# A change to a kernel

A Trainium2 kernel in raw Bass. Each change is traced through the code before it is run; then its result is given, and at the end why.

## The inputs

From the reference program:

~~~python
kernel_name = 'mk_gnn_ffn_d1_gnn_r64_27c195'
_drawn_inputs = setup_inputs
def setup_inputs(seed: int=0):
    np.random.seed(seed)
    _w = jnp.asarray
    def _rec_inputs():
        import jax
        import jax.numpy as jnp
        _gk = jax.random.key(seed)
        x = -0.0003713 + 1 * jax.random.normal(jax.random.fold_in(_gk, 1), (50000, 256), jnp.float32)
        src = jax.random.randint(jax.random.fold_in(_gk, 2), (25000,), 0, 50000, jnp.int32)
        dst = jax.random.randint(jax.random.fold_in(_gk, 3), (25000,), 0, 50000, jnp.int32)
        _o = jnp.argsort(dst, stable=True)
        src = src[_o]
        dst = dst[_o]
        edge_weight = 0.00107675 + 0.999702 * jax.random.normal(jax.random.fold_in(_gk, 12), (25000,), jnp.float32)
        return (x, src, dst, edge_weight)
    x, src, dst, edge_weight = _rec_inputs()
    def _L0_gnn_setup():
        import jax, jax.numpy as jnp
        import numpy as np
        N = 50000
        NNZ = 12500
        D = 256
        key = jax.random.key(seed)
        k1, k2, k3, k4 = jax.random.split(key, 4)
        m = jax.random.normal(k1, (N, D), dtype=jnp.float32)
        row = jnp.sort(jax.random.randint(k2, (NNZ,), 0, N))
        col = jax.random.randint(k3, (NNZ,), 0, N)
        vals = jax.random.normal(k4, (NNZ,), dtype=jnp.float32)
        return {'m': m, 'row': row, 'col': col, 'vals': vals}
    _L0_gnn_all = _L0_gnn_setup()
    _L0_gnn_in = {k: v for k, v in _L0_gnn_all.items() if k in ()}
    del _L0_gnn_all
    def _L0_ffn_setup():
        import math
        import jax, jax.numpy as jnp
        import numpy as np
        CAPACITY_FACTOR = 1.25
        key = jax.random.key(seed)
        ks = jax.random.split(key, 5)
        B, L, D, F, E = (8, 128, 256, 1024, 8)
        h = jax.random.normal(ks[0], (B, L, D), dtype=jnp.float32)
        gate_w = jax.random.normal(ks[1], (D, E), dtype=jnp.float32) * 0.02
        gate_b = jnp.zeros((E,), dtype=jnp.float32)
        w1 = jax.random.normal(ks[2], (E, D, F), dtype=jnp.float32) * (1.0 / math.sqrt(D))
        b1 = jnp.zeros((E, F), dtype=jnp.float32)
        w2 = jax.random.normal(ks[3], (E, F, D), dtype=jnp.float32) * (1.0 / math.sqrt(F))
        b2 = jnp.zeros((E, D), dtype=jnp.float32)
        return {'h': h, 'gate_w': gate_w, 'gate_b': gate_b, 'w1': w1, 'b1': b1, 'w2': w2, 'b2': b2}
    _L0_ffn_all = _L0_ffn_setup()
    _L0_ffn_in = {k: v for k, v in _L0_ffn_all.items() if k in ('gate_w', 'gate_b', 'w1', 'b1', 'w2', 'b2')}
    del _L0_ffn_all
    return {'x': x, 'src': src, 'dst': dst, 'edge_weight': edge_weight, 'L0_ffn_gate_w': _L0_ffn_in['gate_w'], 'L0_ffn_gate_b': _L0_ffn_in['gate_b'], 'L0_ffn_w1': _L0_ffn_in['w1'], 'L0_ffn_b1': _L0_ffn_in['b1'], 'L0_ffn_w2': _L0_ffn_in['w2'], 'L0_ffn_b2': _L0_ffn_in['b2']}
def setup_inputs(seed=0):
    import zlib
    import numpy as np
    out = dict(_drawn_inputs(seed))
    spreads = {'L0_ffn_gate_b': (0.0, 0.1), 'L0_ffn_b1': (0.0, 0.742), 'L0_ffn_b2': (0.0, 0.524)}
    factors = {}
    for name, (base, spread) in spreads.items():
        noise = np.random.default_rng([zlib.crc32(name.encode()), seed]).standard_normal(out[name].shape)
        drawn = base * np.exp(spread * noise) if base else spread * noise
        out[name] = jnp.asarray(drawn.astype(out[name].dtype))
    for name, factor in factors.items():
        out[name] = (out[name] * factor).astype(out[name].dtype)
    return out
~~~

## The kernel

This version passes the check below. Parts that the changes do not touch are left out, as marked.

~~~python
import math
from contextlib import ExitStack
import concourse.bass as bass
from concourse import mybir
ALU = mybir.AluOpType
ACT = mybir.ActivationFunctionType
AX = mybir.AxisListType
F32 = mybir.dt.float32
F32R = mybir.dt.float32r
F16 = mybir.dt.float16
I32 = mybir.dt.int32
U8 = mybir.dt.uint8
P = 128
G = 8
STEP = G * P
EPS = 1e-5
# ... lines 17 to 23 stand in the diff
    def inc(self):
        self.n += 1
        return 1
    def now(self):
        return self.base + self.n
HOLD = 6
INPUTS = 3
def steps(eng, total, unroll, body):
    for r in range(unroll):
        body(0, r)
    with eng.Fori(1, total // unroll) as i:
        for r in range(unroll):
            body(i, r)
    for r in range(total % unroll):
        body(total // unroll, r)
def edge_and_constants(nc, ctx, t):
    x, src, dst, weight = t["x"], t["src"], t["dst"], t["weight"]
    agg = t["agg"]
    N, D = x.shape
    M = src.shape[0]
    S = -(-M // STEP)
    LAST = S - 1
    REPEATED = S * STEP - M
    assert REPEATED < STEP and LAST % HOLD == 0
    def base_of(i, r):
        return M - STEP if (isinstance(i, int) and HOLD * i + r == LAST) else i * (HOLD * STEP) + r * STEP
    def sb(name, shape, dt):
        return ctx.enter_context(nc.sbuf_tensor(name, shape, dt))
    def sem(name):
        return ctx.enter_context(nc.semaphore(name))
# ... lines 54 to 63 left out
    earlier = sb("earlier", [P, 2, G, P], F16)
    stats = sb("e_stats", [P, G, 6], F32)
    mv = sb("e_mv", [P, 2, G, 2], F32)
    std = sb("e_std", [P, 2, G], F32)
    rstd = sb("e_rstd", [P, 2, G], F32)
    offset = sb("e_offset", [P, 2, G], F32)
# ... lines 70 to 74 left out
    shift = sb("shift", [P, G], F32)
    target = sb("target", [P, HOLD, G], I32)
    ones, before, ident, eps = t["ones"], t["before"], t["ident"], t["eps"]
    ps_sum = ctx.enter_context(nc.psum_tensor("ps_sum", [P, G, D], F32))
    ps_cnt = ctx.enter_context(nc.psum_tensor("ps_cnt", [P, 512], F32))
    weights_loaded = sem("weights_loaded")
    set_up = sem("set_up")
    pool_set = sem("pool_set")
# ... lines 83 to 87 left out
    stats_ready = sem("e_stats_ready")
    std_ready = sem("e_std_ready")
# ... lines 90 to 96 left out
    step = sem("e_step")
    BANKS = G * D // 512
    PER_BANK = G // BANKS
    AHEAD = HOLD - 1
    turn = lambda i, r: (HOLD // INPUTS) * i + r // INPUTS
# ... lines 102 to 105 left out
    with nc.Block() as block:
        @block.sync
        def _(sp):
            def load(i, r):
                s, h = HOLD * i + r, r % INPUTS
                if not (isinstance(i, int) and s < INPUTS):
                    sp.wait_ge(edge_done, s + 1 - INPUTS)
                b = base_of(i, r)
                sp.dma_start(dst_col[:, h, :], row_view(dst[bass.ds(b, STEP)])).then_inc(idx_loaded[h], 16)
                sp.dma_start(src_col[:, h, :], row_view(src[bass.ds(b, STEP)])).then_inc(idx_loaded[h], 16)
                sp.dma_start(w_col[:, h, :], row_view(weight[bass.ds(b, STEP)])).then_inc(idx_loaded[h], 16)
                sp.dma_start(src_row[:, h, :], src[bass.ds(b, STEP)].partition_broadcast(P))\
                    .then_inc(idx_loaded[h], 16)
            steps(sp, S, HOLD, load)
            w1, w2, raw = t["w1"], t["w2"], t["raw"]
            WF = raw.shape[1] // 2
# ... lines 122 to 195 left out
            def body(i, r):
                s, h, q = HOLD * i + r, r % 2, r % INPUTS
                zero(i)
                act.wait_ge(stats_ready, s + 1)
                act.activation(std[:, h, :], mv[:, h, :, 1], ACT.Sqrt, bias=eps[:, 0:1]).then_inc(std_ready, 1)
                zero(i)
                act.wait_ge(scale_ready, s + 1)
                if not (isinstance(i, int) and s < 2):
                    act.wait_ge(msg_ready, s - 1)
                for c in range(G):
                    last = act.activation(norm16[:, h, c, :], rows[:, q, c, :], ACT.Identity,
                                          bias=offset[:, h, c:c + 1], scale=rstd[:, h, c:c + 1])
                last.then_inc(norm_done, 1)
                if not (isinstance(i, int) and i == 0):
                    act.wait_ge(added[r], 16 * G * i)
                for b in range(BANKS):
                    zero(i)
                    act.wait_ge(summed, BANKS * s + b + 1)
                    part = slice(b * PER_BANK, (b + 1) * PER_BANK)
                    act.activation(sums[:, r, part, :], ps_sum[:, part, :], ACT.Copy).then_inc(sums_out, 1)
# ... lines 216 to 218 left out
        def _(v):
# ... lines 220 to 225 left out
            SET, PER = 1, 6
# ... lines 227 to 231 left out
            def body(i, r):
# ... lines 233 to 248 left out
                if isinstance(i, int) and s == LAST and REPEATED:
                    assert REPEATED % G == 0
                    v.wait_ge(step, n.now())
                    v.memset(w32[0:REPEATED // G, h, :], 0.0).then_inc(step, 1)
                    n.base += 1
                if not (isinstance(i, int) and s < 2):
                    v.wait_ge(summed, BANKS * (s - 1))
                masks(h, q, range(G // 2))
                v.wait_ge(std_ready, s + 1)
                v.reciprocal(rstd[:, h, :], std[:, h, :]).then_inc(step, n.inc())
                masks(h, q, range(G // 2, G // 2 + 1))
                v.wait_ge(step, n.now())
                v.scalar_tensor_tensor(out=offset[:, h, :], in0=mv[:, h, :, 0], scalar=-1.0, in1=rstd[:, h, :],
                                       op0=ALU.mult, op1=ALU.mult).then_inc(scale_ready, 1)
                masks(h, q, range(G // 2 + 1, G)).then_inc(step, n.inc())
                v.wait_ge(step, n.now())
                for c in range(G):
                    last = v.tensor_tensor(earlier[:, h, c, :],
                                           same[:, h, c, :].rearrange("j (p a) -> j a p", a=G)[:, c, :],
                                           before[:], ALU.mult)
                last.then_inc(masks_ready, 1)
                v.wait_ge(norm_done, s + 1)
                for c in range(G):
                    last = v.tensor_scalar(msg[:, h, c, :], norm16[:, h, c, :], w32[:, h, c:c + 1], None, ALU.mult)
                last.then_inc(msg_ready, 1)
                v.wait_ge(counted, s + 1)
                v.scalar_tensor_tensor(out=shift[:], in0=ps_cnt[:, 0:G], scalar=0.5, in1=shift[:],
                                       op0=ALU.is_gt, op1=ALU.mult).then_inc(step, n.inc())
                v.wait_ge(step, n.now())
                if not (isinstance(i, int) and i == 0):
                    v.wait_ge(added[r], 16 * G * i)
                v.tensor_tensor(target[:, r, :], shift[:], srcf[:, h, :], ALU.add).then_inc(edge_done, 1)
# ... lines 281 to 283 left out
        def _(pe):
            def body(i, r):
# ... lines 286 to 288 left out
                if not (isinstance(i, int) and s == 0):
                    pe.wait_ge(edge_done, s)
                for c in range(G):
                    for b in range(c):
                        pe.matmul(ps_cnt[:, c:c + 1], seen(b, c), ones[:, 0:1], start=(b == 0), stop=False)
                    last = pe.matmul(ps_cnt[:, c:c + 1], earlier[:, h, c, :], ones[:, 0:1],
                                     start=(c == 0), stop=True)
                last.then_inc(counted, 1)
                pe.wait_ge(msg_ready, s + 1)
                for k in range(BANKS):
                    if not (isinstance(i, int) and s == 0):
                        pe.wait_ge(sums_out, BANKS * (s - 1) + k + 1)
                    for c in range(k * PER_BANK, (k + 1) * PER_BANK):
                        for b in range(G):
                            last = pe.matmul(ps_sum[:, c, :], seen(b, c), msg[:, h, b, :],
                                             start=(b == 0), stop=(b == G - 1))
                    last.then_inc(summed, 1)
            steps(pe, S, HOLD, body)
def route_tokens(nc, ctx, t):
    x, agg, slots, out = t["x"], t["agg"], t["slots"], t["out"]
    gate_w, gate_b = t["gate_w"], t["gate_b"]
    N, D = x.shape
# ... lines 311 to 386 stand in the diff
    gated = sem("gated")
    hot_ready = sem("hot_ready")
    ranked = sem("ranked")
    slot_ready = sem("slot_ready")
# ... lines 391 to 399 stand in the diff
            sp.dma_start(gw[:], gate_w.rearrange("(k p) e -> p k e", p=P)).then_inc(consts, 16)
# ... lines 401 to 441 stand in the diff
            pool.affine_select(out=fresh[:], in_=fresh[:], compare_op=ALU.is_ge, fill=0.0, base=-REPEATED,
# ... lines 443 to 450 stand in the diff
                        out=slots[:, :], out_offset=bass.IndirectOffsetOnAxis(ap=slot_i[:, r, g:g + 1], axis=0),
                        in_=rec[:, r, g, :], in_offset=None, bounds_check=E * QUEUE - 1, oob_is_err=False,
                    ).then_inc(sent[r], 16)
            steps(pool, S, RING, body)
            for r in range(RING):
# ... lines 456 to 668 stand in the diff
            v.scalar_tensor_tensor(out=halves[:], in0=halves[:], scalar=2.0, in1=count[:],
                                   op0=ALU.add, op1=ALU.subtract).then_inc(step, n.inc())
# ... lines 671 to 689 stand in the diff
            v.tensor_copy(half_unit[:], wholes[:])
# ... lines 691 to 698 stand in the diff
    first_unit, first_row, first_blank = t["first_unit"], t["first_row"], t["first_blank"]
    half_unit, half_row = t["half_unit"], t["half_row"]
    E, D, F = w1.shape
    N = out.shape[0]
    W = slots.shape[1]
    QUEUE, UNIT, UMAX = t["QUEUE"], t["UNIT"], t["UMAX"]
    KD, KF = D // P, F // P
    SUB = UNIT // P
    WF = KD * F
    assert KF * D == WF and E >= 6 and E % 2 == 0
    BLANK = UNIT + UNIT // 2
    HUGE = 1e4
    LEAD, KEEP = 2, 4
    def sb(name, shape, dt):
        return ctx.enter_context(nc.sbuf_tensor(name, shape, dt))
    def sem(name):
        return ctx.enter_context(nc.semaphore(name))
    raw, whi, wlo = t["raw"], t["whi"], t["wlo"]
# ... lines 717 to 719 left out
    b2b = sb("b2b", [P, E, D], F32)
    b2e = sb("b2e", [P, D], F32)
    rec = sb("u_rec", [P, SUB, W], F32)
    own = sb("own_rec", [P, 2, SUB, W], F32)
    x1 = sb("u_x1", [P, SUB, D], F32)
    keep = sb("keep", [P, KEEP, SUB, D], F32)
    blank = sb("blank", [P, BLANK // P, W], F32)
    token = sb("u_token", [P, SUB], I32)
# ... lines 728 to 740 left out
    ident = t["ident"]
    ps_T = ctx.enter_context(nc.psum_tensor("u_T", [P, KD, UNIT], F32))
    ps_H = ctx.enter_context(nc.psum_tensor("u_H", [P, 2, UNIT], F32))
    ps_Y = ctx.enter_context(nc.psum_tensor("u_Y", [P, SUB, 512], F32))
# ... lines 745 to 754 left out
    split = sem("split")
# ... lines 756 to 762 left out
    turned = sem("u_turned")
# ... lines 764 to 772 left out
    kept = sem("u_kept")
    step = sem("u_step")
# ... lines 775 to 795 left out
    with nc.Block() as block:
# ... lines 797 to 805 left out
            def load(u, row):
                sp.dma_start(rec[:], slots[bass.ds(row, UNIT), :].rearrange("(s p) w -> p s w", p=P))\
                    .then_inc(rec_loaded, 16)
# ... lines 809 to 850 left out
            pool.sem_inc(split, SEED["split"])
# ... lines 852 to 894 left out
            act.sem_inc(kept, SEED["kept"])
# ... lines 896 to 929 left out
        def _(v):
# ... lines 931 to 938 left out
            PER = 6
            def normalise(u):
                v.wait_ge(gathered, 16 * SUB * (u + 1))
                v.tensor_copy(own[:, u % 2], rec[:])
                if not isinstance(u, int):
                    v.wait_ge(turned, u)
                for s in range(SUB):
                    last = v.tensor_scalar(hn[:, s, :], x1[:, s, :], rec[:, s, MEAN:MEAN + 1],
                                           rec[:, s, RSTD:RSTD + 1], ALU.subtract, ALU.mult)
                last.then_inc(hn_ready, 1)
# ... lines 949 to 1037 left out
    N, D = x.shape
    E = gate_w.shape[1]
    C = max(1, math.ceil(CAPACITY_FACTOR * N / E))
    UNIT = 4 * P
    UMAX = -(-C // UNIT)
    QUEUE = (UMAX + 1) * UNIT
# ... lines 1044 to 1047 left out
    t["agg"] = nc.dram_tensor("agg", (AGG, D), F16, kind="Internal").ap()
    t["slots"] = nc.dram_tensor("slots", (E * QUEUE, W), F32, kind="Internal").ap()
    with ExitStack() as outer:
        t["ident"] = outer.enter_context(nc.sbuf_tensor("ident", [P, P], F32))
        t["before"] = outer.enter_context(nc.sbuf_tensor("before", [P, P], F16))
        t["ones"] = outer.enter_context(nc.sbuf_tensor("ones", [P, P], F16))
        t["eps"] = outer.enter_context(nc.sbuf_tensor("eps", [P, 1], F32))
# ... lines 1055 to 1058 left out
        t["raw"] = outer.enter_context(nc.sbuf_tensor("raw", [P, 2 * WF], F32))
        with ExitStack() as ctx:
            edge_and_constants(nc, ctx, t)
        t["whi"] = outer.enter_context(nc.sbuf_tensor("whi", [P, 2, 2 * WF], F32R))
        t["wlo"] = outer.enter_context(nc.sbuf_tensor("wlo", [P, 2, 2 * WF], F32R))
# ... lines 1064 to 1083 left out
~~~

## The check

Each version is built for the chip and then run in the instruction-level simulator with its race detector on. The run must end, and the outputs must be finite and agree with the reference within bounds. A version can fail by a data race, a semaphore race, a deadlock, NaN or inf, wrong values, a read of memory that it has not written, or a refusal by the build. The simulator fills memory that was never written with NaN and refuses most reads of bytes that still belong to an earlier tile.

## Change 1, to the kernel above

~~~diff
--- before.py
+++ after.py
@@ -17,7 +17,8 @@
 CAPACITY_FACTOR = 1.25
 FLAG = float(1 << 20)
 MEAN, RSTD, TOKEN, LOGIT = 0, 1, 2, 3
-RING = 4
+RING = 8
+AGGS = 4
 class Count:
     def __init__(self, base):
         self.base, self.n = base, 0
@@ -311,76 +312,82 @@
     E = gate_w.shape[1]
     KD = D // P
     W = slots.shape[1]
-    C, QUEUE = t["C"], t["QUEUE"]
+    C, QUEUE, UNIT, UMAX = t["C"], t["QUEUE"], t["UNIT"], t["UMAX"]
     S = -(-N // STEP)
     LAST = S - 1
     REPEATED = S * STEP - N
-    assert LAST % RING == 0
+    assert LAST % RING == 0 and RING % AGGS == 0 and S // RING >= 2
     def base_of(i, r):
         s = RING * i + r
         return N - STEP if (isinstance(i, int) and s == LAST) else i * (RING * STEP) + r * STEP
+    def before_of(i, r, back):
+        return (i, r - back) if r >= back else (i - 1, r - back + RING)
     def sb(name, shape, dt):
         return ctx.enter_context(nc.sbuf_tensor(name, shape, dt))
     def sem(name):
         return ctx.enter_context(nc.semaphore(name))
-    xt = sb("xt", [P, 2, G, D], F32)
-    at = sb("at", [P, 2, G, D], F16)
     x1 = sb("x1", [P, RING, G, D], F32)
+    at = sb("at", [P, AGGS, G, D], F16)
     rec = sb("rec", [P, RING, G, W], F32)
     h = sb("h", [P, 2, G, D], F32)
     hT = sb("hT", [P, G * KD, P], F32)
     gw = sb("gw", [P, KD, E], F32)
     gb = sb("gb", [P, E], F32)
+    ident16 = sb("ident16", [P, P], F16)
     stats = sb("t_stats", [P, G, 6], F32)
-    mv = sb("t_mv", [P, 2, G, 2], F32)
     std = sb("t_std", [P, 2, G], F32)
     shift = sb("t_shift", [P, 2, G], F32)
     token_i = sb("token_i", [P, G], I32)
-    token = sb("token", [P, G], F32)
+    token = sb("token", [P, 2, G], F32)
+    stride = sb("stride", [P, 1], F32)
+    repeat = sb("repeat", [P, 1], F32)
     expert_i = sb("expert_i", [P, E], I32)
     expert = sb("expert", [P, E], F32)
     prefer = sb("prefer", [P, E], F32)
-    limit = sb("limit", [P, E], F32)
     fresh = sb("fresh", [P, G], F16)
+    stale = sb("stale", [P, G], F32)
     upto = sb("upto", [P, P], F16)
-    lg = sb("lg", [P, G, E], F32)
     cand = sb("cand", [P, G, E], F32)
     top = sb("top", [P, G], F32)
-    best = sb("best", [P, G], F32)
+    best = sb("best", [P, 2, G], F32)
     hot = sb("hot", [P, 2, G, E], F16)
     place = sb("place", [P, 2, G + 1, E], F32)
-    kept_hot = sb("kept_hot", [P, G, E], F32)
     own = sb("own", [P, G, E], F32)
-    kept = sb("kept", [P, G], F32)
     where = sb("where", [P, G], F32)
+    full = sb("full", [P, G], F32)
     slot_i = sb("slot_i", [P, RING, G], I32)
     ones, before, ident, eps = t["ones"], t["before"], t["ident"], t["eps"]
-    ps_T = ctx.enter_context(nc.psum_tensor("ps_T", [P, G * KD, P], F32))
+    ps_A = ctx.enter_context(nc.psum_tensor("ps_A", [P, G, D], F32))
+    ps_T = ctx.enter_context(nc.psum_tensor("ps_T", [P, 2, 4, P], F32))
     ps_L = ctx.enter_context(nc.psum_tensor("ps_L", [P, 512], F32))
     ps_R = ctx.enter_context(nc.psum_tensor("ps_R", [P, 512], F32))
-    logits = ps_L[:, 0:G * E].rearrange("p (g e) -> p g e", g=G)
-    ranks = ps_R[:, 0:(G + 1) * E].rearrange("p (g e) -> p g e", g=G + 1)
-    bound_i = sb("bound_i", [1, E, t["UMAX"]], I32)
+    logits = ps_L[:, 0:2 * G * E].rearrange("p (b g e) -> p b g e", b=2, g=G)
+    ranks = ps_R[:, 0:2 * (G + 1) * E].rearrange("p (b g e) -> p b g e", b=2, g=G + 1)
+    bound_i = sb("bound_i", [1, E, UMAX], I32)
     filled = sb("filled", [1, E], F32)
     queued = sb("queued", [1, E], F32)
-    over = sb("over", [1, E, t["UMAX"]], F32)
+    over = sb("over", [1, E, UMAX], F32)
+    beyond = sb("beyond", [1, E, UMAX], F32)
     count = sb("count", [1, E], F32)
+    wholes = sb("wholes", [1, E], F32)
+    halves = sb("halves", [1, E], F32)
     begin = sb("begin", [1, E + 1], F32)
     offset = sb("offset", [1, E], F32)
-    beyond = sb("beyond", [1, E, t["UMAX"]], F32)
-    wholes = sb("wholes", [1, E], F32)
-    halves = sb("halves", [1, E], F32)
     half_at = sb("half_at", [1, E], F32)
     first_unit, first_row, first_blank = t["first_unit"], t["first_row"], t["first_blank"]
     half_unit, half_row = t["half_unit"], t["half_row"]
     consts = sem("t_consts")
     split = sem("t_split")
     pool_set = sem("t_pool_set")
-    loaded = [sem(f"t_loaded{r}") for r in range(2)]
+    vector_set = sem("t_vector_set")
+    x_loaded = [sem(f"x_loaded{r}") for r in range(RING)]
+    agg_loaded = [sem(f"agg_loaded{r}") for r in range(AGGS)]
+    agg_up = sem("agg_up")
     x1_ready = sem("x1_ready")
     stats_ready = sem("t_stats_ready")
     std_ready = sem("t_std_ready")
     norm_ready = sem("norm_ready")
+    token_next = sem("token_next")
     h_ready = sem("h_ready")
     turned = sem("turned")
     hT_ready = sem("hT_ready")
@@ -391,9 +398,12 @@
     out_written = [sem(f"out_written{r}") for r in range(RING)]
     sent = [sem(f"sent{r}") for r in range(RING)]
     step = sem("t_step")
-    step_b = sem("t_step_b")
+    scaled = sem("t_scaled")
+    chosen = sem("t_chosen")
+    placed = sem("t_placed")
     BANKS = G * KD * P // 512
     PER_BANK = G * KD // BANKS
+    LEAD = 3
     with nc.Block() as block:
         @block.sync
         def _(sp):
@@ -401,41 +411,41 @@
             sp.dma_start(gb[:], gate_b.partition_broadcast(P)).then_inc(consts, 16)
             def load(i, r):
                 s = RING * i + r
-                if not (isinstance(i, int) and s < 2):
-                    sp.wait_ge(x1_ready, s - 1)
                 b = base_of(i, r)
-                sp.dma_start(xt[:, r % 2], x[bass.ds(b, STEP), :].rearrange("(p g) d -> p g d", g=G))\
-                    .then_inc(loaded[r % 2], 16)
-                sp.dma_start(at[:, r % 2], agg[bass.ds(b, STEP), :].rearrange("(p g) d -> p g d", g=G))\
-                    .then_inc(loaded[r % 2], 16)
-            def store(i, r, b):
+                if not (isinstance(i, int) and s < AGGS):
+                    sp.wait_ge(agg_up, s + 1 - AGGS)
+                    sp.nop(nofuse=True)
+                sp.dma_start(at[:, r % AGGS], agg[bass.ds(b, STEP), :].rearrange("(p g) d -> p g d", g=G))\
+                    .then_inc(agg_loaded[r % AGGS], 16)
+                if not (isinstance(i, int) and i == 0):
+                    sp.wait_ge(out_written[r], 16 * i)
+                    sp.nop(nofuse=True)
+                    sp.wait_ge(h_ready, BANKS * (s + 1 - RING))
+                    sp.nop(nofuse=True)
+                sp.dma_start(x1[:, r], x[bass.ds(b, STEP), :].rearrange("(p g) d -> p g d", g=G))\
+                    .then_inc(x_loaded[r], 16)
+            def store(i, r):
                 sp.wait_ge(x1_ready, RING * i + r + 1)
-                sp.dma_start(out[bass.ds(b, STEP), :].rearrange("(p g) d -> p g d", g=G), x1[:, r])\
+                sp.nop(nofuse=True)
+                sp.dma_start(out[bass.ds(base_of(i, r), STEP), :].rearrange("(p g) d -> p g d", g=G), x1[:, r])\
                     .then_inc(out_written[r], 16)
-            load(0, 0)
-            for r in range(1, RING):
-                load(0, r)
-                store(0, r - 1, base_of(0, r - 1))
-            with sp.Fori(1, S // RING) as i:
-                for r in range(RING):
-                    load(i, r)
-                    if r:
-                        store(i, r - 1, base_of(i, r - 1))
-                    else:
-                        store(i - 1, RING - 1, base_of(i - 1, RING - 1))
+            def body(i, r):
+                if not (isinstance(i, int) and RING * i + r < LEAD):
+                    store(*before_of(i, r, LEAD))
+                load(i, r)
+            steps(sp, S, RING, body)
             n = S // RING
-            load(n, 0)
-            store(n - 1, RING - 1, base_of(n - 1, RING - 1))
+            for back in range(LEAD - 1, 0, -1):
+                store(*before_of(n, 0, back))
             sp.wait_ge(out_written[RING - 1], 16 * n)
-            store(n, 0, base_of(n, 0))
+            store(n, 0)
             for r in range(RING):
                 sp.wait_ge(out_written[r], 16 * (n + (r == 0)))
         @block.gpsimd
         def _(pool):
             pool.iota(token_i[:], [[1, G]], base=0, channel_multiplier=G).then_inc(pool_set, 1)
             pool.iota(expert_i[:], [[1, E]], base=0, channel_multiplier=0).then_inc(pool_set, 1)
-            pool.iota(bound_i[:], [[0, E], [t["UNIT"], t["UMAX"]]], base=0, channel_multiplier=0)\
-                .then_inc(pool_set, 1)
+            pool.iota(bound_i[:], [[0, E], [UNIT, UMAX]], base=0, channel_multiplier=0).then_inc(pool_set, 1)
             pool.memset(fresh[:], 1.0).then_inc(pool_set, 1)
             pool.memset(upto[:], 1.0).then_inc(pool_set, 1)
             pool.wait_ge(pool_set, 5)
@@ -443,8 +453,14 @@
                                pattern=[[1, G]], channel_multiplier=G).then_inc(pool_set, 1)
             pool.affine_select(out=upto[:], in_=upto[:], compare_op=ALU.is_ge, fill=0.0, base=0,
                                pattern=[[1, P]], channel_multiplier=-1).then_inc(pool_set, 1)
+            raw, whi, wlo = t["raw"], t["whi"], t["wlo"]
+            pool.tensor_copy(whi[:, 0, :], raw[:]).then_inc(split, 1)
+            pool.wait_ge(split, 1)
+            pool.tensor_tensor(wlo[:, 0, :], raw[:], whi[:, 0, :].bitcast(F32), ALU.subtract).then_inc(split, 1)
             def body(i, r):
-                pool.wait_ge(slot_ready, RING * i + r + 1)
+                s = RING * i + r
+                pool.wait_ge(slot_ready, s + 1)
+                pool.wait_ge(token_next, s + 1)
                 pool.nop(nofuse=True)
                 for g in range(G):
                     pool.indirect_dma_start(
@@ -456,213 +472,250 @@
                 pool.wait_ge(sent[r], 16 * G * (S // RING + (r < S % RING)))
         @block.scalar
         def _(act):
+            act.wait_ge(vector_set, 1)
+            def deviation(i, r):
+                s = RING * i + r
+                act.wait_ge(stats_ready, s + 1)
+                act.activation(std[:, r % 2, :], rec[:, r, :, RSTD], ACT.Sqrt, bias=eps[:, 0:1])\
+                    .then_inc(std_ready, 1)
+            def number(i, r):
+                s = RING * i + r
+                q = r % 2
+                last_step = isinstance(i, int) and s == LAST
+                if not (isinstance(i, int) and i == 0):
+                    act.wait_ge(sent[r], 16 * G * i)
+                if not (isinstance(i, int) and s == 0):
+                    act.wait_ge(token_next, s)
+                act.activation(rec[:, r, :, TOKEN].bitcast(I32), token[:, q, :], ACT.Identity,
+                               bias=repeat[:, 0:1] if last_step else 0.0)
+                act.activation(token[:, 1 - q, :], token[:, q, :], ACT.Identity, bias=stride[:, 0:1])\
+                    .then_inc(token_next, 1)
             def body(i, r):
                 s = RING * i + r
                 q = r % 2
-                act.wait_ge(stats_ready, s + 1)
-                act.activation(std[:, q, :], mv[:, q, :, 1], ACT.Sqrt, bias=eps[:, 0:1]).then_inc(std_ready, 1)
+                number(i, r)
                 act.wait_ge(norm_ready, s + 1)
                 if not (isinstance(i, int) and s < 2):
                     act.wait_ge(turned, BANKS * (s - 1))
                 act.nop(nofuse=True)
+                def normalise(k):
+                    for g in range(k * G // BANKS, (k + 1) * G // BANKS):
+                        last = act.activation(h[:, q, g, :], x1[:, r, g, :], ACT.Identity,
+                                              bias=shift[:, q, g:g + 1], scale=rec[:, r, g, RSTD:RSTD + 1])
+                    last.then_inc(h_ready, 1)
                 def copy(k):
                     if k == 0 and not (isinstance(i, int) and s < 1):
                         act.wait_ge(gated, s)
                     act.wait_ge(turned, BANKS * s + k + 1)
                     part = slice(k * PER_BANK, (k + 1) * PER_BANK)
-                    act.activation(hT[:, part, :], ps_T[:, part, :], ACT.Copy).then_inc(hT_ready, 1)
-                for k in range(BANKS):
-                    for g in range(k * G // BANKS, (k + 1) * G // BANKS):
-                        last = act.activation(h[:, q, g, :], x1[:, r, g, :], ACT.Identity,
-                                              bias=shift[:, q, g:g + 1], scale=rec[:, r, g, RSTD:RSTD + 1])
-                    last.then_inc(h_ready, 1)
-                    if k:
-                        copy(k - 1)
-                copy(BANKS - 1)
+                    act.activation(hT[:, part, :], ps_T[:, k % 2], ACT.Copy).then_inc(hT_ready, 1)
+                normalise(0)
+                normalise(1)
+                copy(0)
+                normalise(2)
+                copy(1)
+                if not (isinstance(i, int) and s == LAST):
+                    deviation(*((i, r + 1) if r + 1 < RING else (i + 1, 0)))
+                normalise(3)
+                copy(2)
+                copy(3)
+            deviation(0, 0)
             steps(act, S, RING, body)
         @block.tensor
         def _(pe):
+            def aggregate(i, r):
+                s = RING * i + r
+                pe.wait_ge(agg_loaded[r % AGGS], 16 * ((RING // AGGS) * i + r // AGGS + 1))
+                if not (isinstance(i, int) and s == 0):
+                    pe.wait_ge(x1_ready, s)
+                for g in range(G):
+                    last = pe.matmul(ps_A[:, g, :], ident16[:], at[:, r % AGGS, g, :], start=True, stop=True)
+                last.then_inc(agg_up, 1)
             def rank(i, r):
                 s = RING * i + r
                 q = r % 2
                 pe.wait_ge(hot_ready, s + 1)
-                if not (isinstance(i, int) and s < 1):
-                    pe.wait_ge(slot_ready, s)
+                if not (isinstance(i, int) and s < 2):
+                    pe.wait_ge(slot_ready, s - 1)
                 for g in range(G):
-                    pe.matmul(ranks[:, 0:g + 1, :], before[:], hot[:, q, g, :].unsqueeze(1).broadcast_to([P, g + 1, E]),
+                    pe.matmul(ranks[:, q, 0:g + 1, :], before[:],
+                              hot[:, q, g, :].unsqueeze(1).broadcast_to([P, g + 1, E]),
                               start=(g == 0), stop=False, skip_group_check=True)
                 for g in range(G - 1):
-                    pe.matmul(ranks[:, g + 1:G, :], upto[:],
+                    pe.matmul(ranks[:, q, g + 1:G, :], upto[:],
                               hot[:, q, g, :].unsqueeze(1).broadcast_to([P, G - 1 - g, E]),
                               start=False, stop=False, skip_group_check=True)
                 for g in range(G):
-                    last = pe.matmul(ranks[:, G, :], ones[:], hot[:, q, g, :],
+                    last = pe.matmul(ranks[:, q, G, :], ones[:], hot[:, q, g, :],
                                      start=False, stop=(g == G - 1), skip_group_check=True)
                 last.then_inc(ranked, 1)
-            def gate(s, k, i):
+            def gate(i, r, k):
+                s = RING * i + r
+                q = r % 2
                 pe.wait_ge(hT_ready, BANKS * s + k + 1)
-                if not (isinstance(i, int) and isinstance(s, int) and s < 1):
-                    pe.wait_ge(hot_ready, s)
-                else:
-                    pe.wait_ge(consts, 32)
+                if k == 0:
+                    if not (isinstance(i, int) and s < 2):
+                        pe.wait_ge(hot_ready, s - 1)
+                    pe.matmul(logits[:, q], ident[:], gb[:].unsqueeze(1).broadcast_to([P, G, E]),
+                              start=True, stop=False, skip_group_check=True)
                 for g in range(k * G // BANKS, (k + 1) * G // BANKS):
                     for kd in range(KD):
-                        last = pe.matmul(logits[:, g, :], hT[:, g * KD + kd, :], gw[:, kd, :],
-                                         start=(kd == 0), stop=(kd == KD - 1))
+                        last = pe.matmul(logits[:, q, g, :], hT[:, g * KD + kd, :], gw[:, kd, :],
+                                         start=False, stop=(kd == KD - 1), skip_group_check=True)
                 if k == BANKS - 1:
                     last.then_inc(gated, 1)
+            def turn(i, r, k):
+                s = RING * i + r
+                q = r % 2
+                pe.wait_ge(h_ready, BANKS * s + k + 1)
+                if not (isinstance(i, int) and s < 1 and k < 2):
+                    pe.wait_ge(hT_ready, BANKS * s + k - 1)
+                for n in range(PER_BANK):
+                    g, kd = divmod(k * PER_BANK + n, KD)
+                    last = pe.transpose(ps_T[:, k % 2, n, :], h[:, q, g, kd * P:(kd + 1) * P], ident[:])
+                last.then_inc(turned, 1)
             def body(i, r):
                 s = RING * i + r
-                q = r % 2
-                for k in range(BANKS):
-                    pe.wait_ge(h_ready, BANKS * s + k + 1)
-                    if not (isinstance(i, int) and s < 1):
-                        pe.wait_ge(hT_ready, BANKS * (s - 1) + k + 1)
-                    for n in range(k * PER_BANK, (k + 1) * PER_BANK):
-                        g, kd = divmod(n, KD)
-                        last = pe.transpose(ps_T[:, n, :], h[:, q, g, kd * P:(kd + 1) * P], ident[:])
-                    last.then_inc(turned, 1)
-                    if k == 1 and not (isinstance(i, int) and s < 1):
-                        rank(*((i, r - 1) if r else (i - 1, RING - 1)))
-                    if k:
-                        gate(s, k - 1, i)
-                gate(s, BANKS - 1, i)
+                if not (isinstance(i, int) and s == LAST):
+                    aggregate(*((i, r + 1) if r + 1 < RING else (i + 1, 0)))
+                turn(i, r, 0)
+                turn(i, r, 1)
+                gate(i, r, 0)
+                turn(i, r, 2)
+                gate(i, r, 1)
+                turn(i, r, 3)
+                gate(i, r, 2)
+                if not (isinstance(i, int) and s == 0):
+                    rank(*before_of(i, r, 1))
+                gate(i, r, 3)
+            pe.wait_ge(vector_set, 1)
+            pe.wait_ge(consts, 32)
+            aggregate(0, 0)
             steps(pe, S, RING, body)
-            rank(LAST // RING, 0)
+            rank(S // RING, 0)
         @block.vector
         def _(v):
+            v.tensor_copy(ident16[:], ident[:])
+            v.memset(stride[:], float(STEP))
+            v.memset(repeat[:], -float(REPEATED))
+            v.memset(place[:, 1, G, :], 0.0)
             v.wait_ge(pool_set, 7)
-            v.tensor_copy(token[:], token_i[:])
+            v.tensor_scalar(stale[:], fresh[:], -FLAG, FLAG, ALU.mult, ALU.add)
             v.tensor_copy(expert[:], expert_i[:]).then_inc(step, 1)
             v.wait_ge(step, 1)
-            v.tensor_scalar(prefer[:], expert[:], -1.0, float(E), ALU.mult, ALU.add)
-            v.tensor_scalar(limit[:], expert[:], float(QUEUE), float(C), ALU.mult, ALU.add)
-            v.tensor_scalar(place[:, 1, G, :], expert[:], float(QUEUE), None, ALU.mult).then_inc(step, 1)
+            v.tensor_scalar(prefer[:], expert[:], -1.0, float(E), ALU.mult, ALU.add).then_inc(step, 1)
             v.wait_ge(step, 2)
-            v.wait_ge(consts, 32)
-            SET, PER_A, PER_B, CHOICE = 2, 4, 12, 6
-            def steps_before(i, r, back):
-                return (i, r - back) if r >= back else (i - 1, r - back + RING)
-            def statistics(i, r, n):
-                s = RING * i + r
-                q = r % 2
-                last_step = isinstance(i, int) and s == LAST
-                v.wait_ge(loaded[q], 32 * ((RING // 2) * i + r // 2 + 1))
-                if not (isinstance(i, int) and i == 0):
-                    v.wait_ge(sent[r], 16 * G * i)
-                    v.wait_ge(out_written[r], 16 * i)
-                v.tensor_tensor(x1[:, r], xt[:, q], at[:, q], ALU.add).then_inc(x1_ready, 1)
-                if not (isinstance(i, int) and s < 2):
-                    slot(*steps_before(i, r, 2), Count((s - 2) * PER_B + CHOICE))
+            v.tensor_copy(token[:, 0, :], token_i[:]).then_inc(vector_set, 1)
+            SET = 2
+            def add(i, r):
+                s = RING * i + r
+                v.wait_ge(agg_up, s + 1)
+                v.wait_ge(x_loaded[r], 16 * (i + 1))
+                v.tensor_tensor(x1[:, r], ps_A[:], x1[:, r], ALU.add).then_inc(x1_ready, 1)
+            def statistics(i, r):
+                s = RING * i + r
                 v.wait_ge(x1_ready, s + 1)
                 for g in range(G):
                     last = v.bn_stats(stats[:, g, :], x1[:, r, g, :])
-                last.then_inc(step, n.inc())
-                if last_step:
-                    v.tensor_scalar(token[:], token[:], -float(REPEATED), None, ALU.add).then_inc(step, n.inc())
-                else:
-                    v.engine_nop().then_inc(step, n.inc())
-                v.wait_ge(step, n.now())
+                last.then_inc(step, 1)
+                if not (isinstance(i, int) and i == 0):
+                    v.wait_ge(sent[r], 16 * G * i)
+                v.wait_ge(step, s + (1 + SET))
                 v.nop(nofuse=True)
                 for g in range(G):
-                    last = v.bn_aggr(mv[:, q, g, :], stats[:, g, :])
+                    last = v.bn_aggr(rec[:, r, g, MEAN:RSTD + 1], stats[:, g, :])
                 last.then_inc(stats_ready, 1)
-            def scales(i, r, n):
+            def scales(i, r):
                 s = RING * i + r
                 q = r % 2
-                v.tensor_copy(rec[:, r, :, TOKEN].bitcast(I32), token[:]).then_inc(step, n.inc())
-                v.wait_ge(step, n.now())
-                v.tensor_scalar(token[:], token[:], float(STEP), None, ALU.add)
-                v.tensor_copy(rec[:, r, :, MEAN], mv[:, q, :, 0])
                 v.wait_ge(std_ready, s + 1)
-                v.reciprocal(rec[:, r, :, RSTD], std[:, q, :]).then_inc(step, n.inc())
-                v.wait_ge(step, n.now())
-                v.scalar_tensor_tensor(out=shift[:, q, :], in0=mv[:, q, :, 0], scalar=-1.0,
-                                       in1=rec[:, r, :, RSTD], op0=ALU.mult, op1=ALU.mult)\
-                    .then_inc(norm_ready, 1)
-                assert n.n == PER_A, n.n
-            def choice(i, r, n):
+                v.reciprocal(rec[:, r, :, RSTD], std[:, q, :]).then_inc(scaled, 1)
+                v.wait_ge(scaled, s + 1)
+                if not (isinstance(i, int) and s < 2):
+                    v.wait_ge(h_ready, BANKS * (s - 1))
+                v.scalar_tensor_tensor(out=shift[:, q, :], in0=rec[:, r, :, MEAN], scalar=-1.0,
+                                       in1=rec[:, r, :, RSTD], op0=ALU.mult, op1=ALU.mult).then_inc(norm_ready, 1)
+            def choice(i, r):
                 s = RING * i + r
                 q = r % 2
+                n = Count(s * 4)
                 last_step = isinstance(i, int) and s == LAST
                 v.wait_ge(gated, s + 1)
-                v.tensor_tensor(lg[:], logits, gb[:].unsqueeze(1).broadcast_to([P, G, E]), ALU.add)\
-                    .then_inc(step_b, n.inc())
-                v.wait_ge(step_b, n.now())
-                v.tensor_reduce(top[:], lg[:], AX.X, ALU.max).then_inc(step_b, n.inc())
-                v.wait_ge(step_b, n.now())
+                v.tensor_reduce(top[:], logits[:, q], AX.X, ALU.max).then_inc(chosen, n.inc())
+                v.wait_ge(chosen, n.now())
                 less = rec[:, r, :, LOGIT:LOGIT + E]
-                v.tensor_tensor(less, lg[:], top[:].unsqueeze(2).broadcast_to([P, G, E]), ALU.subtract)\
-                    .then_inc(step_b, n.inc())
-                v.wait_ge(step_b, n.now())
+                v.tensor_tensor(less, logits[:, q], top[:].unsqueeze(2).broadcast_to([P, G, E]), ALU.subtract)\
+                    .then_inc(chosen, n.inc())
+                v.wait_ge(chosen, n.now())
                 v.scalar_tensor_tensor(out=cand[:], in0=less, scalar=0.0,
                                        in1=prefer[:].unsqueeze(1).broadcast_to([P, G, E]),
-                                       op0=ALU.is_equal, op1=ALU.mult).then_inc(step_b, n.inc())
-                v.wait_ge(step_b, n.now())
-                v.tensor_reduce(best[:], cand[:], AX.X, ALU.max).then_inc(step_b, n.inc())
-                v.wait_ge(step_b, n.now())
+                                       op0=ALU.is_equal, op1=ALU.mult).then_inc(chosen, n.inc())
+                v.wait_ge(chosen, n.now())
+                v.tensor_reduce(best[:, q, :], cand[:], AX.X, ALU.max).then_inc(chosen, n.inc())
+                v.wait_ge(chosen, n.now())
+                assert n.n == 4
+                first = own[:] if last_step else hot[:, q]
+                pick = v.tensor_tensor(first, cand[:], best[:, q, :].unsqueeze(2).broadcast_to([P, G, E]), ALU.is_equal)
                 if last_step:
-                    v.tensor_tensor(own[:], cand[:], best[:].unsqueeze(2).broadcast_to([P, G, E]), ALU.is_equal)\
-                        .then_inc(step_b, n.inc())
-                    v.wait_ge(step_b, n.now())
-                    v.tensor_tensor(hot[:, q], own[:], fresh[:].unsqueeze(2).broadcast_to([P, G, E]), ALU.mult)\
-                        .then_inc(hot_ready, 1)
-                else:
-                    v.tensor_tensor(hot[:, q], cand[:], best[:].unsqueeze(2).broadcast_to([P, G, E]), ALU.is_equal)\
-                        .then_inc(hot_ready, 1)
-                    v.engine_nop().then_inc(step_b, n.inc())
-            def slot(i, r, n):
+                    pick.then_inc(chosen, 1)
+                    v.wait_ge(chosen, n.now() + 1)
+                    pick = v.tensor_tensor(hot[:, q], own[:], fresh[:].unsqueeze(2).broadcast_to([P, G, E]), ALU.mult)
+                pick.then_inc(hot_ready, 1)
+            def slot(i, r):
                 s = RING * i + r
                 q = r % 2
+                n = Count(s * 4)
+                last_step = isinstance(i, int) and s == LAST
                 v.wait_ge(ranked, s + 1)
                 v.wait_ge(hot_ready, s + 1)
-                v.tensor_tensor(place[:, q], ranks, place[:, 1 - q, G, :].unsqueeze(1).broadcast_to([P, G + 1, E]),
-                                ALU.add).then_inc(step_b, n.inc())
-                v.wait_ge(step_b, n.now())
-                v.tensor_tensor(kept_hot[:], place[:, q, 0:G, :], limit[:].unsqueeze(1).broadcast_to([P, G, E]),
-                                ALU.is_lt)
-                v.tensor_tensor(own[:], place[:, q, 0:G, :], hot[:, q], ALU.mult).then_inc(step_b, n.inc())
-                v.wait_ge(step_b, n.now())
-                v.tensor_tensor(kept_hot[:], kept_hot[:], hot[:, q], ALU.mult).then_inc(step_b, n.inc())
-                v.tensor_reduce(where[:], own[:], AX.X, ALU.add).then_inc(step_b, n.inc())
-                v.wait_ge(step_b, n.now())
-                v.tensor_reduce(kept[:], kept_hot[:], AX.X, ALU.add).then_inc(step_b, n.inc())
-                v.wait_ge(step_b, n.now())
-                v.scalar_tensor_tensor(out=where[:], in0=kept[:], scalar=-FLAG, in1=where[:],
-                                       op0=ALU.mult, op1=ALU.add).then_inc(step_b, n.inc())
-                v.wait_ge(step_b, n.now())
-                v.tensor_scalar(slot_i[:, r, :], where[:], FLAG, None, ALU.add).then_inc(slot_ready, 1)
-                assert n.n == PER_B - CHOICE, n.n
+                v.tensor_tensor(place[:, q], ranks[:, q],
+                                place[:, 1 - q, G, :].unsqueeze(1).broadcast_to([P, G + 1, E]),
+                                ALU.add).then_inc(placed, n.inc())
+                v.wait_ge(placed, n.now())
+                v.tensor_tensor(own[:], place[:, q, 0:G, :], hot[:, q], ALU.mult).then_inc(placed, n.inc())
+                v.wait_ge(placed, n.now())
+                v.tensor_reduce(where[:], own[:], AX.X, ALU.add).then_inc(placed, n.inc())
+                v.wait_ge(placed, n.now())
+                v.tensor_scalar(full[:], where[:], float(C), FLAG, ALU.is_ge, ALU.mult)
+                v.scalar_tensor_tensor(out=where[:], in0=best[:, q, :], scalar=-float(QUEUE), in1=where[:],
+                                       op0=ALU.mult, op1=ALU.add).then_inc(placed, n.inc())
+                v.wait_ge(placed, n.now())
+                assert n.n == 4
+                if last_step:
+                    v.tensor_tensor(full[:], full[:], stale[:], ALU.add).then_inc(placed, 1)
+                    v.wait_ge(placed, n.now() + 1)
+                v.scalar_tensor_tensor(out=slot_i[:, r, :], in0=where[:], scalar=float(E * QUEUE), in1=full[:],
+                                       op0=ALU.add, op1=ALU.add).then_inc(slot_ready, 1)
             def body(i, r):
                 s = RING * i + r
-                a = Count(s * PER_A + SET)
-                statistics(i, r, a)
-                scales(i, r, a)
+                add(i, r)
+                statistics(i, r)
+                if not (isinstance(i, int) and s < 2):
+                    slot(*before_of(i, r, 2))
+                scales(i, r)
                 if not (isinstance(i, int) and s == 0):
-                    choice(*steps_before(i, r, 1), Count((s - 1) * PER_B))
+                    choice(*before_of(i, r, 1))
             steps(v, S, RING, body)
-            n = LAST // RING
-            slot(*steps_before(n, 0, 1), Count((LAST - 1) * PER_B + CHOICE))
-            choice(n, 0, Count(LAST * PER_B))
-            slot(n, 0, Count(LAST * PER_B + CHOICE))
-            raw, whi, wlo = t["raw"], t["whi"], t["wlo"]
-            v.tensor_copy(whi[:, 0, :], raw[:]).then_inc(split, 1)
-            n = Count(S * PER_A + SET)
+            n = S // RING
+            slot(*before_of(n, 0, 1))
+            choice(n, 0)
+            slot(n, 0)
+            n = Count(S + SET)
             v.wait_ge(slot_ready, S)
-            v.tensor_tensor(filled[:], place[0:1, LAST % 2, G, :], limit[0:1, :], ALU.min).then_inc(step, n.inc())
+            v.tensor_scalar(queued[:], place[0:1, LAST % 2, G, :], float(C), None, ALU.min).then_inc(step, n.inc())
             v.wait_ge(step, n.now())
-            v.scalar_tensor_tensor(out=queued[:], in0=expert[0:1, :], scalar=-float(QUEUE), in1=filled[:],
-                                   op0=ALU.mult, op1=ALU.add).then_inc(step, n.inc())
-            v.wait_ge(step, n.now())
-            v.tensor_tensor(over[:], queued[:].unsqueeze(2).broadcast_to([1, E, t["UMAX"]]), bound_i[:], ALU.is_gt)\
+            v.scalar_tensor_tensor(out=filled[:], in0=expert[0:1, :], scalar=float(QUEUE), in1=queued[:],
+                                   op0=ALU.mult, op1=ALU.add)
+            v.tensor_tensor(over[:], queued[:].unsqueeze(2).broadcast_to([1, E, UMAX]), bound_i[:], ALU.is_gt)\
                 .then_inc(step, n.inc())
             v.wait_ge(step, n.now())
             v.tensor_reduce(count[:], over[:], AX.X, ALU.add).then_inc(step, n.inc())
-            v.tensor_scalar(queued[:], queued[:], -float(t["UNIT"] // 2), None, ALU.add).then_inc(step, n.inc())
+            v.tensor_scalar(queued[:], queued[:], -float(UNIT // 2), None, ALU.add).then_inc(step, n.inc())
             v.wait_ge(step, n.now())
-            v.tensor_tensor(beyond[:], queued[:].unsqueeze(2).broadcast_to([1, E, t["UMAX"]]), bound_i[:], ALU.is_gt)\
+            v.tensor_tensor(beyond[:], queued[:].unsqueeze(2).broadcast_to([1, E, UMAX]), bound_i[:], ALU.is_gt)\
                 .then_inc(step, n.inc())
             v.tensor_scalar(wholes[:], count[:], -1.0, 1.0, ALU.add, ALU.max).then_inc(step, n.inc())
+            v.memset(begin[:], 0.0)
             v.wait_ge(step, n.now())
             v.tensor_reduce(halves[:], beyond[:], AX.X, ALU.add).then_inc(step, n.inc())
             v.wait_ge(step, n.now())
@@ -671,19 +724,18 @@
             v.wait_ge(step, n.now())
             v.scalar_tensor_tensor(out=count[:], in0=halves[:], scalar=1.0, in1=wholes[:],
                                    op0=ALU.max, op1=ALU.add).then_inc(step, n.inc())
-            v.memset(begin[:], 0.0).then_inc(step, n.inc())
             v.wait_ge(step, n.now())
             for e in range(E):
-                v.scalar_tensor_tensor(out=begin[:, e + 1:e + 2], in0=count[:, e:e + 1], scalar=1.0,
-                                       in1=begin[:, e:e + 1], op0=ALU.max, op1=ALU.add).then_inc(step, n.inc())
+                v.tensor_tensor(begin[:, e + 1:e + 2], count[:, e:e + 1], begin[:, e:e + 1], ALU.add)\
+                    .then_inc(step, n.inc())
                 v.wait_ge(step, n.now())
             v.tensor_tensor(wholes[:], wholes[:], begin[:, 0:E], ALU.add).then_inc(step, n.inc())
             v.tensor_scalar(offset[:], expert[0:1, :], float(QUEUE), None, ALU.mult).then_inc(step, n.inc())
             v.wait_ge(step, n.now())
-            v.scalar_tensor_tensor(out=offset[:], in0=begin[:, 0:E], scalar=-float(t["UNIT"]), in1=offset[:],
+            v.scalar_tensor_tensor(out=offset[:], in0=begin[:, 0:E], scalar=-float(UNIT), in1=offset[:],
                                    op0=ALU.mult, op1=ALU.add).then_inc(step, n.inc())
             v.wait_ge(step, n.now())
-            v.scalar_tensor_tensor(out=half_at[:], in0=wholes[:], scalar=float(t["UNIT"] // 2), in1=offset[:],
+            v.scalar_tensor_tensor(out=half_at[:], in0=wholes[:], scalar=float(UNIT // 2), in1=offset[:],
                                    op0=ALU.mult, op1=ALU.add).then_inc(step, n.inc())
             v.wait_ge(step, n.now())
             v.tensor_copy(first_unit[:], begin[:])
@@ -691,8 +743,6 @@
             v.tensor_copy(half_row[:], half_at[:])
             v.tensor_copy(first_row[:], offset[:])
             v.tensor_copy(first_blank[:], filled[:]).then_inc(step, n.inc())
-            v.wait_ge(split, 1)
-            v.tensor_tensor(wlo[:, 0, :], raw[:], whi[:, 0, :].bitcast(F32), ALU.subtract)
 def run_experts(nc, ctx, t):
     slots, out = t["slots"], t["out"]
     w1, b1, w2, b2 = t["w1"], t["b1"], t["w2"], t["b2"]
~~~

### Trace

1. Hunks in order.
- Constants: `RING` 4 to 8, new `AGGS = 4`.
- Allocations: `xt`, `mv`, `lg`, `limit` go; `at` gets 4 slots, `x1` and `rec` 8; `ident16`, `stride`, `repeat`, `stale`, `full` are new. PSUM: `ps_A` new, `ps_T` shrinks, `logits` and `ranks` get two halves each.
- Semaphores: `x_loaded`, `agg_loaded`, `agg_up`, `vector_set`, `token_next`, `scaled`, `chosen`, `placed`.
- Sync: loads into `at` and `x1`, stores `LEAD = 3` steps behind.
- GpSimd: takes over the `whi`/`wlo` split; scatter also waits on `token_next`.
- Scalar: `deviation`, `number`, reordered `normalise`/`copy`.
- Tensor: `aggregate`, bias matmul in `gate`, `turn`, halved `rank`.
- Vector: `add`, `statistics`, `scales`, `choice`, `slot` rewritten.
- Tail: `queued`/`filled` swapped, `memset(begin)` moved, split lines removed.

2. Sizes. N = 50000, STEP = 1024, S = 49, LAST = 48, REPEATED = 176. 48 % 8 = 0, 8 % 4 = 0, 49 // 8 = 6, so the assert holds. KD = 2, BANKS = 4, PER_BANK = 4. C = 7813, UMAX = 16, QUEUE = 8704.

3. PSUM. `ps_A` is 8·256·4 = 8192 B (4 banks), `ps_T` 2·4·128·4 = 4096 B (2 banks), `ps_L` and `ps_R` one each: 8 of 8. `logits` uses columns 0:128 of `ps_L`, 64 per half, and `ranks` 0:144 of `ps_R`, 72 per half. Both halves of each therefore lie in one 2 KiB bank.

4. SBUF. Removed: `xt` 16 KiB, `at` 8, `x1` 32, total 56 KiB. Now: `x1` 64 plus `at` 16, total 80 KiB, so 24 KiB more. WF = 2048: `raw` 16 KiB, `whi` and `wlo` 32 KiB each. With `h` 16 and `hT` 8 the sum is 184 KiB. The value of W is left out. The columns used reach LOGIT + E = 11, which gives `rec` at least 64·44 = 2816 B. The small tiles add about 5.6 KiB, so the printed sum is about 192 KiB, below the usable 208 KiB.

5. Does the sync queue close a cycle? Trip s issues store(s−3), waiting `x1_ready ≥ s−2`, then load(s). At s = 3, store(0) needs add(0), which needs loads 0, already issued. At s = 4 the `at` load waits `agg_up ≥ 1`, given by `aggregate(0, 0)`. At s = 8 the `x1[:, 0]` load waits `out_written[0] ≥ 16` (store(0), issued at trip 3) and `h_ready ≥ 4` (all normalises of step 0). Vector's own reads of `x1[:, 0]` precede `norm_ready`, hence `h_ready`. Stores: the body covers 0..45, the tail `before_of(6,0,2)` = 46 and 47, then 48 after `out_written[7] ≥ 96`, which orders the overlapping rows. Final counts: 112 for r = 0, 96 otherwise, matching stores 0, 8, …, 48.

6. `ps_A`. aggregate(s) waits `x1_ready ≥ s`, so add(s−1) has finished reading; add(s) waits `agg_up ≥ s+1`. Each matmul has `start=True, stop=True` on its own 256 columns, so nothing accumulates. Both operands are F16. `ident16` is written before `vector_set`, which Tensor awaits.

7. `ps_T`. turn(s,k) writes bank k % 2 after `hT_ready ≥ 4s+k−1`, meaning copy k−2 is complete: s = 0, k = 2 needs 1, s = 1, k = 0 needs 3. Scalar's order normalise 0, 1, copy 0, normalise 2, copy 1, deviation(s+1), normalise 3 meets Tensor's order. deviation(s+1) needs `stats_ready ≥ s+2`, which Vector gives in body s+1 after add(s+1); aggregate(s+1) heads Tensor's body s. No cycle appears.

8. Written-bits. `gate` at k = 0 has the one `start=True`, on 64 columns; it clears bits, not data, so the other half stays readable. The later matmuls add onto columns the bias matmul set. In `rank`, g = 0 starts, and later columns are overwritten on first touch. Values are sound.

9. Can Tensor write `ps_L` while Vector reads it? The guard was `pe.wait_ge(hot_ready, s)`, and is now `pe.wait_ge(hot_ready, s - 1)`, skipped for s < 2. It proves only that choice(s−2) is done. choice(s−1) reads `logits[:, 1-q]` twice, in `tensor_reduce(top…)` and the subtract.
- Vector body 1: add(1), statistics(1), scales(1) raising `norm_ready` to 2, then choice(0) after `gated ≥ 1`.
- Scalar body 1: `norm_ready ≥ 2`, normalise 0 and 1, copy(0) after `gated ≥ 1` and `turned ≥ 5`, raising `hT_ready` to 5.
- Tensor body 1: aggregate(2) waits `x1_ready ≥ 2`, turns wait `h_ready` and `hT_ready`, gate(1,0) waits `hT_ready ≥ 5`, then writes `logits[:, 1]`.
The last Vector event on that chain is `norm_ready = 2`, which comes before choice(0). The first wait on `hot_ready ≥ 1` is in rank(0), after gate(1,2). So gates 0 and 1 of step 1 write columns 64:128 of `ps_L` with nothing ordering them against Vector's reads of columns 0:64. All 128 partitions are involved. The Trainium skill's page "PSUM — Partial Sum Buffer" states that a TensorE write and a VectorE read in one bank and quadrant collide even on disjoint columns, and that guards go by bank. This is an unordered pair in one bank. At s = 20 the wait is `hot_ready ≥ 19`, choice(18), and choice(19) is exposed in the same way.

10. `ps_R` likewise. rank(s) now waits `slot_ready ≥ s−1`, that is slot(s−2). rank(1) waits `hot_ready ≥ 2`: choice(1) sits at the end of Vector body 2, after slot(0) in that body. slot(0)'s read of `ranks` completed at `placed ≥ 1`, awaited by Vector before choice(1) is issued. In general slot(s−1) precedes choice(s) in body s+1, and the tail keeps slot(47) before choice(48). That chain closes this bank.

11. Same-engine neighbours on Vector. In `slot`, `tensor_scalar(full[:], where[:], …)` reads `where` and the next instruction overwrites `where` with no wait: a write after a read on an in-order queue. `full` carries no increment, and its reader waits on `placed` from the following instruction. `memset(begin[:], 0.0)` lost its increment; the next `wait_ge(step)` counts only earlier instructions, but two later incremented instructions are awaited before `begin` is read. These are weaker suspicions, and the `begin` one arrives only in the tail.

12. `rec` and counts. `bn_aggr` writes MEAN and variance after `sent[r] ≥ 128·i`; deviation reads RSTD after `stats_ready`, the reciprocal overwrites it after `std_ready`. `step` is 2 after set-up, so `s + 3` matches, and the tail base 51 = 2 + 49. number(s) writes TOKEN ahead of the instruction that raises `token_next`, which the scatter awaits. `chosen` and `placed` run 4 per step, with the extra one only at step 48.

13. Slot values. best = E − e, so where − best·QUEUE + E·QUEUE = rank + e·QUEUE; FLAG = 2^20 exceeds 69631 and drops full or repeated rows. The lines consuming `split` in `run_experts` use that function's own semaphore.

14. Weighing. Shapes, space and semaphore counts hold, and no deadlock was traced. The fault of step 9 is structural: from step 1 onward, on every trip, Tensor's writes to `ps_L` in gates 0 and 1 lack any order against choice(s−1)'s reads in the same bank. In time Vector probably reads first, so a detector that compares only bytes could miss it, which leaves some chance of a pass. The same-engine pairs of step 11 would fall in the same class. The forecast is a data race, a bank conflict on `ps_L`.

Verdict before the run: it fails with a data race (chance of passing: 27 in 100).

### Result

The version failed with a data race.

~~~text
PsumBankConflict: PSUM bank conflict (core 0): PE WRITE(ps_L) and the earlier DVE READ(ps_L) both use PSUM bank 6, partitions 0-31, and nothing orders them: the earlier instruction is DVE instruction #1253 and engine PE is only synchronized with DVE instructions through #1251.
Prior Instruction I-7027 : DVE TensorTensor wait:S[t_chosen]>=1 out=[dt.float32@rec_set+3:[[704, 128], [11, 8], [1, 8]]] in=[dt.float32@ps_L_set:[[512, 128], [1, 64]], dt.float32@top_set:[[8, 128], [1, 8], [0, 8]]] op=AluOpType.subtract  update:S[t_chosen]++1
Current Instruction I-5525 :  PE Matmult wait:S[hT_ready]>=5 out=[dt.float32@ps_L_set+64:[[512, 128], [1, 64]]] in=[dt.float32@gb_set:[[8, 128], [0, 8], [1, 8]], dt.float32@ident_set:[[128, 128], [1, 128]]] start_tensor_calc=True stop_tensor_calc=False tile_size=(128, 128) tile_position=(0, 0) 
~~~

## Trying a fix

Step 9 found this: PE is ordered only through DVE #1251, while #1253 is choice(0)'s subtract reading `ps_L`, and I-5525 is gate(1, 0)'s bias matmul at column 64 of bank 6. The repair must make `gate` await choice(s−1), the guard before change 1.

~~~diff
--- before.py
+++ after.py
@@ -555,6 +555,6 @@
                 pe.wait_ge(hT_ready, BANKS * s + k + 1)
                 if k == 0:
-                    if not (isinstance(i, int) and s < 2):
-                        pe.wait_ge(hot_ready, s - 1)
+                    if not (isinstance(i, int) and s == 0):
+                        pe.wait_ge(hot_ready, s)
                     pe.matmul(logits[:, q], ident[:], gb[:].unsqueeze(1).broadcast_to([P, G, E]),
                               start=True, stop=False, skip_group_check=True)
~~~

`hot_ready` at s follows both reads of `logits` in choice(s−1), and every later gate of the step follows the wait. No cycle arises: choice(s−1) needs gate(s−1, 3), rank(s−2), aggregate(s) and deviation(s), all issued earlier. No count or space changes. `ps_R` is already ordered by choice(s) following slot(s−1). What remains is a fault hidden behind the first, such as the unwaited overwrite of `where`. Chance of passing: 83 in 100.

The patched version passed the check.

The pass confirms that restoring the wait orders both halves of `ps_L`, and that no second fault stops the check; the patched version was not run on a chip. The patch cures the fault. It gives up the overlap of gates 0 and 1 of step s with choice(s−1), so the second half of `logits` no longer buys one. Separate banks would need a free bank, and step 3 counts 8 of 8 in use. `ps_R` needs no mending.

## Why change 1 failed

The rule that decides the case stands in the message and in the Trainium skill's page "PSUM — Partial Sum Buffer", which agree: two engines must be ordered by bank × quadrant, even on disjoint columns. Before the change, `pe.wait_ge(hot_ready, s)` protected these lines. By that page, an overlap in time on a chip raises `PSUM_COLLISION` and mostly gives the reader wrong data; whether it overlaps there is not run.

The trace in hindsight. Step 9 decided it, with the right pair and `hT_ready ≥ 5`. Step 11 miscounts: three later incremented instructions, not two, are awaited before `begin` is read (the `tensor_reduce` and the `scalar_tensor_tensor` into `halves`, then the one into `count`), which does not change its point. Step 14's doubt about a detector "that compares only bytes" is settled: the message judges by bank and partitions. The second suspicions of step 11, `full`/`where` and `memset(begin[:], 0.0)`, stand unchanged in the patched version, and the check does not object to them. Step 4 rested on the left-out W; the message's stride of 11 confirms the value behind 2816 B. Step 13's remark on `split` rested on partly left-out lines. Step 10's closing of `ps_R` under the looser wait holds in the patched version, which keeps that wait and passes.

To carry over. When a change double-buffers a PSUM result and loosens the wait by one step, check that the two halves lie in different 2 KiB banks or quadrants. If they share both a bank and a quadrant, the matmul must still be ordered after the other engine's last read of either half, by its own wait or through other waits, as `ps_R` is here.
